# A change to a kernel

A Trainium2 kernel in raw Bass. Each change is traced through the code before it is run; then its result is given, and at the end why.

## The inputs

The reference program's inputs, by name, type and shape:

~~~text
x: float32 [2, 512, 512]
ctx_1024: float32 [2, 8192, 512]
mask_SxS2_bk0: bool [512, 8192]
L0_xattn_Wq: float32 [512, 512]
L0_xattn_bq: float32 [512]
L0_xattn_Wk: float32 [512, 512]
L0_xattn_bk: float32 [512]
L0_xattn_Wv: float32 [512, 512]
L0_xattn_bv: float32 [512]
L0_attn_W_dq: float32 [512, 128]
L0_attn_W_uq: float32 [128, 512]
L0_attn_W_dkv: float32 [512, 128]
L0_attn_W_uk: float32 [128, 512]
L0_attn_W_uv: float32 [128, 512]
L0_attn_W_o: float32 [512, 512]
L0_ffn_sim_matrix: float32 [512, 16]
L0_ffn_gates: float32 [16]
L0_ffn_q_proj: float32 [16, 512, 128]
L0_ffn_k_proj: float32 [16, 512, 128]
L0_ffn_v_proj: float32 [16, 512, 128]
L0_ffn_o_proj: float32 [16, 128, 512]
~~~

## The kernel

This version passes the check below. Parts that the changes do not touch are left out, as marked.

~~~python
from contextlib import ExitStack
import concourse.bass as bass
from concourse import mybir
F32 = mybir.dt.float32
F32R = mybir.dt.float32r
I32 = mybir.dt.int32
U8 = mybir.dt.uint8
ALU = mybir.AluOpType
ACT = mybir.ActivationFunctionType
AX = mybir.AxisListType
P = 128
B, S, D = 2, 512, 512
KEYS = 8192
NT = B * S // P
QT = S // P
DC = D // P
KB = 512
NB = KEYS // KB
KC = KB // P
NH, DK = 16, 32
DCQ = 128
E, H = 16, 128
EPS = 1e-5
BIG = 1e30
# ... lines 25 to 36 stand in the diff
        count[0] += 1
        ins.then_inc(sem, 1)
        eng.wait_ge(sem, count[0])
    return link
def apart(eng, waited):
    eng.sem_inc(waited, 1)
def layernorm_stats(dve, link, x, stats, mv, varp, rows_ready=None):
    for t in range(NT):
        if rows_ready is not None:
            rows_ready(t)
        link(dve.bn_stats(stats[:, t, :], x[:, t, :]))
    for t in range(NT):
        ins = dve.bn_aggr(mv[:, t, :], stats[:, t, :])
    link(ins)
# ... lines 51 to 57 stand in the diff
        mask = m.sb("mask_rows", [P, 2, KEYS], U8)
        wraw, wvraw = m.sb("wraw", [P, 2, DC, D]), m.sb("wv_raw", [P, DC, D])
        Mhi, Mlo = m.sb("M_hi", [P, DC, D], F32R), m.sb("M_lo", [P, DC, D], F32R)
        xnThi, xnTlo = m.sb("xnT_hi", [P, DC, B * S], F32R), m.sb("xnT_lo", [P, DC, B * S], F32R)
        brows, dot, colsum = m.sb("bias_rows", [P, 2, D]), m.sb("dot", [P, D]), m.sb("colsum", [P, 2 * DC])
        wgcol, bb = m.sb("g_bias", [P, DC]), m.sb("bb", [P, 1])
        chl = m.sb("wqbk_halves", [P, DC, 2], F32R)
        cpair, csum = m.sb("c_pair", [P, NT, 2]), m.sb("c_sum", [P, NT])
        stats, mv = m.sb("stats", [P, NT, 6]), m.sb("mv", [P, NT, 2])
        varp, std, rstd = (m.sb(n, [P, NT]) for n in ("varp", "std", "rstd"))
        red, act_f = m.sb("red", [P, QT, NB]), m.sb("act_f", [P, NB])
        lower, grid = m.sb("lower", [P, NB, NB]), m.sb("grid", [P, NB, NB])
        iota_i, iota, rank, number = m.sb("iota_i", [P, NB], I32), m.sb("iota", [P, NB]), m.sb("rank", [P, NB]), m.sb("number", [P, NB])
        order, total = m.sb("order", [P, NB]), m.sb("total", [P, 1])
        bv, bv_in = m.sb("bv_rows", [P, D]), m.sem("bv_in")
        x_in, b_in, wv_in = m.sem("x_in"), m.sem("b_in"), m.sem("wv_in")
        w_in = [m.sem("wq_in"), m.sem("wk_in")]
        mask_in = [m.sem("mask_in0"), m.sem("mask_in1")]
        ones_set, ident_set = m.sem("ones_set"), m.sem("ident_set")
        pool_step, dve_step = m.sem("a_pool_step"), m.sem("a_dve_step")
        var_ready, std_ready, xn_ready = m.sem("var_ready"), m.sem("std_ready"), m.sem("xn_ready")
        w_turned, w_hi, w_lo = m.sem("w_turned"), m.sem("w_hi"), m.sem("w_lo")
        x_turned, x_hi, x_lo = m.sem("x_turned"), m.sem("x_hi"), m.sem("x_lo")
        m_ready, m_hi, m_lo = m.sem("m_ready"), m.sem("m_hi"), m.sem("m_lo")
        bias_ready, chl_ready = m.sem("g_bias_ready"), m.sem("chl_ready")
        g_ready, g_hi, g_lo, c_ready = m.sem("g_ready"), m.sem("g_hi_ready"), m.sem("g_lo_ready"), m.sem("c_ready")
        red_ready, any_ready = m.sem("red_ready"), m.sem("any_ready")
        halves = ((0, 0), (1, 0), (0, 1))
        with nc.Block() as block:
            @block.sync
            def _(sp):
                sp.dma_start(wraw[:, 0], io["Wq"].rearrange("(c p) e -> p c e", p=P)).then_inc(w_in[0], 16)
                sp.dma_start(x[:], io["x"].rearrange("b (t p) d -> p (b t) d", p=P)).then_inc(x_in, 16)
                sp.dma_start(wraw[:, 1], io["Wk"].rearrange("(c p) e -> p c e", p=P)).then_inc(w_in[1], 16)
                for i, n in enumerate(("bq", "bk")):
                    sp.dma_start(brows[:, i], io[n].rearrange("(a d) -> a d", a=1).to_broadcast([P, D])).then_inc(b_in, 16)
                sp.dma_start(bv[:], io["bv"].rearrange("(a d) -> a d", a=1).to_broadcast([P, D])).then_inc(bv_in, 16)
                for t in range(QT):
                    if t == 2:
                        sp.dma_start(wvraw[:], io["Wv"].rearrange("(c p) e -> p c e", p=P)).then_inc(wv_in, 16)
                    if t >= 2:
                        sp.wait_ge(red_ready, t - 1)
                    sp.dma_start(mask[:, t % 2], io["mask"].rearrange("(t p) k -> t p k", p=P)[t]).then_inc(mask_in[t % 2], 16)
                for i, n in enumerate(("dq", "dkv")):
                    sp.dma_start(T["dqkv"][:, i], io[n].rearrange("(c p) e -> p c e", p=P)).then_inc(T["weights_in"], 16)
                for n in ("uq", "uk", "uv"):
                    sp.dma_start(T[n][:], io[n]).then_inc(T["weights_in"], 16)
            @block.gpsimd
            def _(pool):
                link = chained(pool, pool_step)
                link(pool.memset(ident[:], 0.0))
                pool.affine_select(out=ident[:], in_=ident[:], compare_op=ALU.not_equal, fill=1.0, base=0,
                                   pattern=[[-1, P]], channel_multiplier=1).then_inc(ident_set, 1)
                link(pool.memset(lower[:], 0.0))
                link(pool.affine_select(out=lower[:], in_=lower[:], compare_op=ALU.is_ge, fill=1.0, base=0,
                                        pattern=[[-1, NB], [1, NB]], channel_multiplier=0))
                link(pool.iota(iota_i[:], pattern=[[1, NB]], base=0, channel_multiplier=0))
                pool.tensor_copy(iota[:], iota_i[:]).then_inc(ones_set, 1)
                pool.wait_ge(xn_ready, NT)
                pool.wait_ge(bv_in, 16)
                link(pool.tensor_tensor(x[:], x[:], bv[:].unsqueeze(1).to_broadcast([P, NT, D]), ALU.add))
                pool.wait_ge(wv_in, 16)
                link(pool.tensor_copy(T["Wvhi"][:], wvraw[:]))
                pool.tensor_tensor(T["Wvlo"][:], wvraw[:], T["Wvhi"][:].bitcast(F32), ALU.subtract).then_inc(pool_step, 1)
            @block.scalar
            def _(act):
                def weights_hi(i):
                    act.wait_ge(w_turned, i + 1)
                    act.copy(wThi[:, i // 2, (i % 2) * 512:(i % 2) * 512 + 512], ps[:, i % 2]).then_inc(w_hi, 1)
                for i in range(DC):
                    weights_hi(i)
                act.wait_ge(var_ready, 1)
                act.activation(std[:], varp[:], ACT.Sqrt).then_inc(std_ready, 1)
                for i in range(DC, 2 * DC):
                    weights_hi(i)
                for i in range(DC):
                    act.wait_ge(m_ready, i + 1)
                    act.activation(Mhi[:, i], ps[:, 2 + i % 2], ACT.Copy, scale=XSCALE).then_inc(m_hi, 1)
                    for t in (2 * i, 2 * i + 1):
                        act.wait_ge(x_turned, t + 1)
                        act.copy(xnThi[:, :, t * P:(t + 1) * P], ps[:, t % 2].rearrange("p (c r) -> p c r", c=DC)).then_inc(x_hi, 1)
                act.wait_ge(bias_ready, 1)
                for i in range(2 * DC):
                    half, j = divmod(i, DC)
                    act.wait_ge(g_ready, i + 1)
                    act.activation(T["ghi"][:, j, half * 512:half * 512 + 512], ps[:, 5 + i % 2], ACT.Identity,
                                   bias=wgcol[:, j:j + 1], scale=1.0).then_inc(g_hi, 1)
            @block.vector
            def _(dve):
# ... lines 147 to 168 left out
                def dots(which):
                    for j in range(DC):
                        link(dve.tensor_tensor_reduce(out=dot[:], in0=wraw[:, 1 - which, j], in1=brows[:, which], scale=1.0,
                                                      scalar=0.0, op0=ALU.mult, op1=ALU.add,
                                                      accum_out=colsum[:, which * DC + j:which * DC + j + 1]))
# ... lines 174 to 196 left out
                def g_low(i):
                    half, j = divmod(i, DC)
                    at = slice(half * 512, half * 512 + 512)
# ... lines 200 to 219 left out
                link(dve.tensor_reduce(order[:], grid[:], AX.X, ALU.add))
                link(dve.memset(T["live"][:], 0))
                link(dve.tensor_copy(T["live"][:, 0:NB], order[:]))
# ... lines 223 to 228 left out
            def _(pe):
                pe.wait_ge(ident_set, 1)
                for i in range(2 * DC):
                    w, e = divmod(i, DC)
# ... lines 233 to 259 left out
                for i in range(2 * DC):
                    half, j = divmod(i, DC)
                    if j == 0:
                        pe.wait_ge(x_lo, (half + 1) * QT)
# ... lines 264 to 271 left out
                    for d in range(DC):
                        for a, b in halves:
                            ins = pe.matmul(ps[:, 5 + i % 2], M[a][:, d, j * P:(j + 1) * P],
                                            xT[b][:, d, half * 512:half * 512 + 512], start=n == 0, stop=n == 3 * DC - 1)
# ... lines 276 to 278 left out
                for t in range(NT):
                    for d in range(DC):
                        for a, h in enumerate((xnThi, xnTlo)):
# ... lines 282 to 284 left out
def cross_attention(nc, T, io):
    with ExitStack() as ctx:
        m = Mem(nc, ctx)
# ... lines 288 to 328 left out
        with nc.Block() as block:
            @block.sync
            def _(sp):
# ... lines 332 to 334 left out
                context = io["ctx"].rearrange("s (b k p) d -> s b p k d", k=KC, p=P)
                masks = io["mask"].rearrange("(t p) (b k) -> b p t k", p=P, k=KB)
                def load(r):
                    b = sp.value_load(live[0:1, bass.ds(r, 1)], min_val=0, max_val=NB - 1)
                    first = isinstance(r, int)
                    for s in range(B):
                        if not first:
                            sp.wait_ge(turned[s], r * DC + DC)
                            apart(sp, T["waited"])
                            sp.wait_ge(split[s], r * 2 + 2)
                            apart(sp, T["waited"])
                        sp.dma_start(raw[:, s], context[s, b]).then_inc(ctx_in[s], 16)
                        if s == 0:
                            if not first:
                                sp.wait_ge(bias_ready, r + 1)
                                apart(sp, T["waited"])
                            sp.dma_start(mask[:], masks[b]).then_inc(mblk_in, 16)
                load(0)
                count = taken(sp, load)
# ... lines 354 to 530 left out
def latents(nc, T, io):
    with ExitStack() as ctx:
        m = Mem(nc, ctx)
# ... lines 534 to 551 left out
        GROUPS = [(which, c, half) for half in range(2) for which in range(2) for c in range(DC)]
        def columns(c_row):
            return xnT[:].rearrange("p t d -> p (t d)").rearrange("p (c r) -> p c r", c=DC)[:, :, c_row * P:(c_row + 1) * P]
        with nc.Block() as block:
            @block.gpsimd
            def _(pool):
                pool.wait_ge(T["weights_in"], T["weights_total"])
                for n, w in enumerate(("uq", "uk", "uv")):
# ... lines 560 to 563 left out
            def _(act):
# ... lines 565 to 580 left out
                for i in range(4):
                    half, which = divmod(i, 2)
                    act.wait_ge(l_ready, i + 1)
                    act.copy(lhi[:, which, half * 512:half * 512 + 512], ps[:, 6 + i % 2]).then_inc(lhi_ready, 1)
                for n, (which, c, half) in enumerate(GROUPS):
                    act.wait_ge(qk_ready, n + 1)
                    act.copy(T["qkT"][which][0][:, c, half * 512:half * 512 + 512], ps[:, n % 4]).then_inc(qk_hi, 1)
# ... lines 588 to 592 left out
            def _(dve):
# ... lines 594 to 620 left out
                for i in range(4):
                    half, which = divmod(i, 2)
                    at = slice(half * 512, half * 512 + 512)
                    dve.wait_ge(lhi_ready, i + 1)
                    dve.tensor_tensor(llo[:, which, at], ps[:, 6 + i % 2], lhi[:, which, at].bitcast(F32),
                                      ALU.subtract).then_inc(llo_ready, 1)
                for n, (which, c, half) in enumerate(GROUPS):
                    at = slice(half * 512, half * 512 + 512)
                    dve.wait_ge(qk_hi, n + 1)
                    dve.tensor_tensor(T["qkT"][which][1][:, c, at], ps[:, n % 4], T["qkT"][which][0][:, c, at].bitcast(F32),
                                      ALU.subtract).then_inc(qk_lo, 1)
            @block.tensor
            def _(pe):
                def turn_acc(t):
                    if t >= 2:
                        pe.wait_ge(a_lo, t - 1)
                    for d in range(DC):
                        ins = pe.transpose(ps[:, t % 2, d * P:(d + 1) * P], acc[:, t, d * P:(d + 1) * P], ident[:])
                    ins.then_inc(a_turned, 1)
                def turn_norm(t):
                    pe.wait_ge(xn_ready, t + 1)
                    if t >= 2:
                        pe.wait_ge(x_copied, t - 1)
                    for d in range(DC):
                        ins = pe.transpose(ps[:, 4 + t % 2, d * P:(d + 1) * P], xn[:, t, d * P:(d + 1) * P], ident[:])
                    ins.then_inc(x_turned, 1)
                turn_acc(0)
                for t in range(NT):
                    if t + 1 < NT:
                        turn_acc(t + 1)
                    pe.wait_ge(a_lo, t + 1)
                    if t >= 2:
                        pe.wait_ge(x_ready, t - 1)
                    aT, wv, n = (aThi, aTlo), (T["Wvhi"], T["Wvlo"]), 0
                    for d in range(DC):
                        for a, b in halves:
                            ins = pe.matmul(ps[:, 2 + t % 2], aT[a][:, t % 2, d], wv[b][:, d], start=n == 0,
                                            stop=n == 3 * DC - 1)
                            n += 1
                    ins.then_inc(v_ready, 1)
                    if t >= 2:
                        turn_norm(t - 2)
                turn_norm(NT - 2)
                turn_norm(NT - 1)
                pe.wait_ge(T["weights_in"], T["weights_total"])
                for i in range(4):
                    half, which = divmod(i, 2)
                    pe.wait_ge(x_copied, (half + 1) * QT)
                    if i >= 2:
                        pe.wait_ge(llo_ready, i - 1)
                    for d in range(DC):
                        at = slice(d * B * S + half * 512, d * B * S + half * 512 + 512)
                        ins = pe.matmul(ps[:, 6 + i % 2], T["dqkv"][:, which, d], xnT[:].rearrange("p t d -> p (t d)")[:, at],
                                        start=d == 0, stop=d == DC - 1)
                    ins.then_inc(l_ready, 1)
                pe.wait_ge(w_split, 6)
                l = (lhi, llo)
                for n, (which, c, half) in enumerate(GROUPS):
                    pe.wait_ge(llo_ready, 2 * half + which + 1)
                    if n >= 4:
                        pe.wait_ge(qk_lo, n - 3)
                    for k, (a, b) in enumerate(halves):
                        ins = pe.matmul(ps[:, n % 4], (whi, wlo)[a][which][:, c * P:(c + 1) * P],
                                        l[b][:, which, half * 512:half * 512 + 512], start=k == 0, stop=k == 2)
                    ins.then_inc(qk_ready, 1)
                    if n % 2:
                        t = n // 2
                        pe.wait_ge(llo_ready, 2 + 2 * (t // QT))
                        if t >= 2:
                            pe.wait_ge(val_copied, t - 1)
                        for k, (a, b) in enumerate(halves):
                            ins = pe.matmul(ps[:, 4 + t % 2], l[a][:, 1, t * P:(t + 1) * P], (whi, wlo)[b][2][:],
                                            start=k == 0, stop=k == 2)
                        ins.then_inc(val_ready, 1)
def heads(nc, T, io):
    HC = P // DK
    SC = float(DK) ** -0.5
    AHEAD = 2
    UNITS = [(b, g) for b in range(B) for g in range(3)]
    PARTS = (((0, 0, 0),), ((1, 512, 0),), ((3, 896, 0), (2, 1024, P)))
    SPAN = ((0, 512), (512, 384), (896, 384))
    COLUMN = {kt: at for part in PARTS for kt, at, _ in part}
# ... lines 703 to 709 stand in the diff
        q3 = [m.sb(f"q3_{j}", [3 * DK + 2, B * S], F32R) for j in range(HC)]
        k3 = [m.sb(f"k3_{j}", [3 * DK + 2, B * S], F32R) for j in range(HC)]
        pT = [m.sb(f"head_probsT{i}", [P, B, 1280])[:] for i in range(RING - 1)]
        pT.append(T["latent"][:].rearrange("p a d -> p (a d)").rearrange("p (b n) -> p b n", b=B))
        rmax = m.sb("head_max", [P, 2, NT])
        tri, closed_r, ident_r = m.sb("tri", [P, S]), m.sb("closed", [P, P], F32R), m.sb("ident_twice", [P, 2, P], F32R)
        mrow = [[m.sb(f"max_row_{h}{j}", [NT, P], F32R) for h in ("hi", "lo")] for j in range(2)]
        hb = m.sb("head_sum_rows", [P, 2, S])
        wraw, same = T["Wo"], m.sb("same", [P, HC * NT])
# ... lines 719 to 725 stand in the diff
        unit_ready, p_ready = m.sem("unit_ready"), m.sem("hp_ready")
        pv_ready, o_copied, l_copied = m.sem("hpv_ready"), m.sem("ho_copied"), m.sem("hl_copied")
        ROW, UNIT, TURN, PV = 0, 2, 5, 6
# ... lines 729 to 769 stand in the diff
                link(pool.tensor_copy(same[:], ident[:, 0:HC * NT]))
                for c in range(1, NH // HC):
                    link(pool.tensor_tensor(same[:], same[:], ident[:, c * HC * NT:(c + 1) * HC * NT], ALU.add))
                link(pool.tensor_copy(T["place"][:].rearrange("p t (k e) -> p t k e", e=DK),
                                      same[:].rearrange("p (k t) -> p t k", t=NT).unsqueeze(3).to_broadcast([P, NT, HC, DK])))
                def sums(pair, b):
                    s = pair * B + b
                    pool.wait_ge(l_copied, s + 1)
                    for i in range(2):
                        h = 2 * pair + i
# ... lines 780 to 787 stand in the diff
            def _(pe):
                def row(h, t):
# ... lines 790 to 796 stand in the diff
                              k3[j][0:3 * DK, b * S:b * S + (q + 1) * P], start=True, stop=True).then_inc(row_ready, 1)
                def turn_max(h):
                    pe.wait_ge(row_read, (h + 1) * NT)
                    if h >= 1:
                        pe.wait_ge(max_lo, h)
                    pe.transpose(ps[0:NT, TURN, 0:P], rmax[:, h % 2], ident[:]).then_inc(max_turned, 1)
                def unit(h, v):
                    j, (b, g) = h % HC, UNITS[v]
                    if v == 0:
                        pe.wait_ge(max_in[j], (h // HC + 1) * 32)
                    n = h * NU + v
                    if n >= 3:
                        pe.wait_ge(p_ready, n - 2)
                    for kt, _, col in PARTS[g]:
                        w, k0 = S - kt * P, b * S + kt * P
                        pe.matmul(ps[:, UNIT + g, col:col + w], k3[j][:, k0:k0 + P], q3[j][:, k0:k0 + w],
                                  start=col == 0, stop=False, skip_group_check=True)
                    n = len(PARTS[g])
                    pe.matmul(ps[:, UNIT + g, 0:n * P], closed_r[:], ident_r[:, 0:n].rearrange("p n q -> p (n q)"), start=False,
                              stop=True, skip_group_check=True).then_inc(unit_ready, 1)
                def value(pair, b, tiles):
                    s = pair * B + b
                    if 0 in tiles:
                        pe.wait_ge(p_ready, (2 * pair + 1) * NU + (b + 1) * 3)
                        if s >= 2:
                            pe.wait_ge(o_copied, s - 1)
                            pe.wait_ge(l_copied, s - 1)
                    v0, l0 = 2 * (pair % 2), 2 - 2 * (pair % 2)
                    for kt in tiles:
                        w, at = S - kt * P, COLUMN[kt]
                        for quarter, i, ones in ((v0, 0, 0), (v0 + 1, 1, 0), (l0, 0, 1), (l0 + 1, 1, 1)):
                            h = 2 * pair + i
                            lhsT = T["ones"][:, 0:DK] if ones else T["v"][:, b * QT + kt, h * DK:(h + 1) * DK]
                            ins = pe.matmul(ps[quarter * DK:(quarter + 1) * DK, PV + s % 2, kt * P:S], lhsT,
                                            pT[h % RING][:, b, at:at + w], start=kt == 0, stop=kt == QT - 1)
                    if QT - 1 in tiles:
                        ins.then_inc(pv_ready, 1)
                for t in range(NT):
                    row(0, t)
                row(1, 0)
                row(1, 1)
                turn_max(0)
                for t in range(2, NT):
                    row(1, t)
                pe.wait_ge(ones_set, HC)
                pe.wait_ge(tri_set, 3)
                for k in range(NH + 2):
                    def rows(*ts):
                        if k + AHEAD < NH:
                            for t in ts:
                                row(k + AHEAD, t)
                    def units(*vs):
                        if k < NH:
                            for v in vs:
                                unit(k, v)
                    def values(*tiles):
                        if k >= 2:
                            value((k - 2) // 2, k % 2, tiles)
                    rows(0, 1)
                    if k + 1 < NH:
                        turn_max(k + 1)
                    units(0)
                    rows(2)
                    units(1)
                    values(0, 1)
                    rows(3)
                    units(2)
                    rows(4)
                    units(3)
                    values(2, 3)
                    rows(5)
                    units(4)
                    rows(6, 7)
                    units(5)
            @block.scalar
            def _(act):
                def max_high(h):
                    act.wait_ge(max_turned, h + 1)
                    if h >= 2:
                        act.wait_ge(max_in[(h - 2) % HC], ((h - 2) // HC + 1) * 32)
                    act.activation(mrow[h % 2][0][:], ps[0:NT, TURN, 0:P], ACT.Copy, scale=-1.0).then_inc(max_hi, 1)
                def probs(h, v):
                    b, g = UNITS[v]
                    at, n = SPAN[g]
                    act.wait_ge(unit_ready, h * NU + v + 1)
# ... lines 882 to 886 left out
                def output(pair, b):
                    s = pair * B + b
                    v0, l0 = 2 * (pair % 2) * DK, (2 - 2 * (pair % 2)) * DK
                    act.wait_ge(pv_ready, s + 1)
                    act.copy(oT[v0:v0 + 2 * DK, pair // 2, b * S:(b + 1) * S], ps[v0:v0 + 2 * DK, PV + s % 2]).then_inc(o_copied, 1)
                    if s >= 2:
                        act.wait_ge(sums_in[s % 2], 32 * (s // 2))
                    act.copy(hb[l0:l0 + 2 * DK, s % 2], ps[l0:l0 + 2 * DK, PV + s % 2]).then_inc(l_copied, 1)
                for j in range(HC):
                    act.copy(k3[j][3 * DK:3 * DK + 2].rearrange("a (t p) -> a t p", p=P),
                             T["ones"][3 * DK:3 * DK + 2].unsqueeze(1).to_broadcast([2, NT, P])).then_inc(ones_set, 1)
                max_high(0)
                for k in range(NH + 2):
                    if k + 1 < NH:
                        max_high(k + 1)
                    for v in range(NU if k < NH else 0):
# ... lines 903 to 905 left out
                    if k >= NH:
                        output((k - 2) // 2, k % 2)
            @block.vector
            def _(dve):
# ... lines 910 to 924 left out
                for h in range(1, NH):
# ... lines 926 to 930 left out
                max_low(NH - 1)
def experts(nc, T, io):
    Q3 = 3 * H
    with ExitStack() as ctx:
        m = Mem(nc, ctx)
# ... lines 936 to 953 left out
        L, L2, key, sel1, sel2, put, on, g, ex = (m.sb(n, [P, NT, E]) for n in (
            "logits", "logits2", "key", "sel1", "sel2", "put", "on", "gated", "gate_exp"))
# ... lines 956 to 977 left out
        with nc.Block() as block:
# ... lines 979 to 1054 left out
            def _(dve):
# ... lines 1056 to 1058 left out
                dve.reciprocal(inv[:], T["sums"][:]).then_inc(inv_ready, 1)
# ... lines 1060 to 1128 left out
                for logits, sel in ((L, sel1), (L2, sel2)):
# ... lines 1130 to 1132 left out
                    if sel is sel1:
# ... lines 1134 to 1136 left out
                    if sel is sel1:
# ... lines 1138 to 1153 left out
                with dve.Fori(1, E // 2 + 1) as r:
                    for n in range(U):
                        j, t = divmod(n, NT)
# ... lines 1157 to 1161 left out
            def _(pe):
# ... lines 1163 to 1216 left out
                with pe.Fori(1, E // 2 + 1) as r:
                    for n in range(U):
                        j, t = divmod(n, NT)
# ... lines 1220 to 1232 left out
def expert_attention(nc, T, io, out):
# ... lines 1234 to 1237 left out
    with ExitStack() as ctx:
        m = Mem(nc, ctx)
        ps, x, ident, w, y = T["ps"], T["x"], T["ident"], T["w"], T["y"]
        qkT = m.sb("qkT", [P, 2, B * S])
# ... lines 1242 to 1251 left out
        unit_ready, added, set_aside, aside_added = (m.sem(n) for n in ("unit_ready", "unit_added", "set_aside", "aside_added"))
# ... lines 1253 to 1257 left out
        dves = [n + 1 - a for n, a in enumerate(acts)]
# ... lines 1259 to 1267 left out
        with nc.Block() as block:
# ... lines 1269 to 1276 left out
            def _(pe):
                def turn_qk(b):
                    for which in range(2):
                        if b == 1:
                            pe.wait_ge(qk_copied, which + 1)
                        for k in range(QT):
                            ins = pe.transpose(ps[:, UNIT + which, k * P:(k + 1) * P], y[:, b * QT + k, which * H:(which + 1) * H], ident[:])
                        ins.then_inc(qk_turned, 1)
                def round_(i, part):
                    if part == 0 and i < NT:
# ... lines 1287 to 1293 left out
                        pe.matmul(ps[:, SCORE + i % 2], qkT[:, 0, i * P:(i + 1) * P], qkT[:, 1, b * S:(b + 1) * S],
# ... lines 1295 to 1318 left out
                def unit(n):
# ... lines 1320 to 1328 left out
                    for i, (a, b) in enumerate(((ohi, T["ohi"]), (olo, T["ohi"]), (ohi, T["olo"]))):
                        ins = pe.matmul(ps[:, UNIT + n % 3], a[:, t], b[:, e], start=i == 0, stop=i == 2)
                    ins.then_inc(unit_ready, 1)
                schedule(round_, unit)
            @block.scalar
            def _(act):
                def copy_qk(b):
                    for which in range(2):
                        act.wait_ge(qk_turned, 2 * b + which + 1)
                        act.copy(qkT[:, which, b * S:(b + 1) * S], ps[:, UNIT + which]).then_inc(qk_copied, 1)
# ... lines 1339 to 1357 left out
                def unit(n):
                    t, e = UNITS[n]
                    if by_act[n]:
                        act.wait_ge(unit_ready, n + 1)
                        if t >= 2 and e == 1:
                            act.wait_ge(aside_added, (t - 1) * (NA - 1))
                        act.activation(aside[:, t % 2, e // ASIDE], ps[:, UNIT + n % 3], ACT.Copy,
                                       scale=w[:, t, e:e + 1]).then_inc(set_aside, 1)
                schedule(round_, unit)
            @block.gpsimd
            def _(pool):
                def unit(n):
                    t, e = UNITS[n]
                    if by_act[n] and e >= ASIDE:
                        k, i = e // ASIDE, t % 2
                        pool.wait_ge(set_aside, acts[n])
                        if k == 1:
                            if t >= 2:
                                pool.wait_ge(x_ready, t - 1)
                            pool.tensor_tensor(aside_sum[:, i], aside[:, i, 0], aside[:, i, 1], ALU.add).then_inc(aside_added, 1)
                        else:
                            pool.wait_ge(aside_added, (t - i) * (NA - 1) + 2 * (k - 2) + i + 1)
                            pool.tensor_tensor(aside_sum[:, i], aside_sum[:, i], aside[:, i, k], ALU.add).then_inc(aside_added, 1)
                schedule(lambda i, part: None, unit)
            @block.vector
            def _(dve):
                last_add = {}
                def round_(i, part):
                    if part == 0 and i < NT:
                        dve.wait_ge(s_ready, i + 1)
                        dve.tensor_reduce(rmax[:, i:i + 1], ps[:, SCORE + i % 2], AX.X, ALU.max).then_inc(dve_step, 1)
                        dve.wait_ge(dve_step, i + 1)
                        dve.tensor_scalar(nb[:, i:i + 1], rmax[:, i:i + 1], -SC, None, ALU.mult).then_inc(nb_ready, 1)
                    if part == 2 and 2 <= i <= NT + 1:
                        u = i - 2
                        dve.wait_ge(p_ready, u + 1)
                        dve.reciprocal(rinv[:, u:u + 1], rsum[:, u:u + 1]).then_inc(r_ready, 1)
                        dve.wait_ge(r_ready, u + 1)
                        dve.wait_ge(pv_ready, u + 1)
                        dve.tensor_scalar(o[:, u], ps[:, PV, 0:H], rinv[:, u:u + 1], None, ALU.mult).then_inc(o_ready, 1)
                    if part == 3 and i >= 3:
                        u = i - 3
                        dve.wait_ge(o_hi, u + 1)
                        dve.tensor_tensor(olo[:, u], ps[:, TURN, 0:P], ohi[:, u].bitcast(F32), ALU.subtract).then_inc(o_lo, 1)
                def other_experts(t):
                    dve.wait_ge(added, last_add[t])
                    dve.wait_ge(aside_added, (t - t % 2) * (NA - 1) + 2 * (NA - 2) + t % 2 + 1)
                    dve.tensor_tensor(x[:, t], x[:, t], aside_sum[:, t % 2], ALU.add).then_inc(x_ready, 1)
                def unit(n):
                    t, e = UNITS[n]
                    if not by_act[n]:
                        dve.wait_ge(unit_ready, n + 1)
                        if e > 0:
                            dve.wait_ge(added, last_add[t])
                        dve.scalar_tensor_tensor(out=x[:, t], in0=ps[:, UNIT + n % 3], scalar=w[:, t, e:e + 1], in1=x[:, t],
                                                 op0=ALU.mult, op1=ALU.add).then_inc(added, 1)
                        last_add[t] = dves[n]
                    if e == 3 and t % 2 and t >= 3:
                        other_experts(t - 3)
                        other_experts(t - 2)
                schedule(round_, unit)
                other_experts(NT - 2)
                other_experts(NT - 1)
def program(nc, io, out):
    with ExitStack() as ctx:
        m = Mem(nc, ctx)
        T = {"ps": ctx.enter_context(nc.psum_tensor("ps", [P, 8, 512], F32))}
        T["x"] = m.sb("x", [P, NT, D])
        T["ident"] = m.sb("ident", [P, P])
        T["ones"] = m.sb("ones", [P, P])
        T["waited"] = m.sem("waited")
        T["weights_in"], T["weights_total"] = m.sem("weights_in"), 5 * 16
        T["acc"] = m.sb("acc", [P, NT, D])
        T["Wvhi"], T["Wvlo"] = m.sb("Wv_hi", [P, DC, D], F32R), m.sb("Wv_lo", [P, DC, D], F32R)
        T["Wohi"], T["Wolo"] = T["Wvhi"], T["Wvlo"]
        T["sums"], T["place"] = m.sb("head_sums", [P, P]), m.sb("place", [P, NT, P], F32R)
        with ExitStack() as early:
            m = Mem(nc, early)
            T["m_run"], T["l_run"] = m.sb("m_run", [P, NT]), m.sb("l_run", [P, NT])
            latent_weights = m.sb("latent_weights", [P, 5, D])
            T["dqkv"] = latent_weights[:, 0:2].rearrange("p i (c e) -> p i c e", e=DCQ)
            T["uq"], T["uk"], T["uv"] = (latent_weights[:, 2 + i] for i in range(3))
            with ExitStack() as front:
                m = Mem(nc, front)
# ... lines 1442 to 1448 stand in the diff
            T["qkT"] = [[m.sb(f"{n}T_{h}", [P, DC, B * S], F32R) for h in ("hi", "lo")] for n in ("q", "k")]
            latents(nc, T, io)
            T["Wo"], T["latent"] = latent_weights[:, 0:DC], latent_weights
            heads(nc, T, io)
        with ExitStack() as late:
            m = Mem(nc, late)
            T["xnhi"], T["xnlo"] = m.sb("xn3T_hi", [P, DC, B * S], F32R), m.sb("xn3T_lo", [P, DC, B * S], F32R)
            T["ohi"], T["olo"] = m.sb("O_hi", [P, E, D], F32R), m.sb("O_lo", [P, E, D], F32R)
            T["w"], T["y"] = m.sb("w", [P, NT, E]), T["acc"][:, :, 0:3 * H]
            experts(nc, T, io)
            expert_attention(nc, T, io, out)
_INS = {"x": "x", "ctx": "ctx_1024", "mask": "mask_SxS2_bk0", "Wq": "L0_xattn_Wq", "bq": "L0_xattn_bq",
        "Wk": "L0_xattn_Wk", "bk": "L0_xattn_bk", "Wv": "L0_xattn_Wv", "bv": "L0_xattn_bv", "dq": "L0_attn_W_dq",
        "uq": "L0_attn_W_uq", "dkv": "L0_attn_W_dkv", "uk": "L0_attn_W_uk", "uv": "L0_attn_W_uv", "Wo": "L0_attn_W_o",
        "sim": "L0_ffn_sim_matrix", "gates": "L0_ffn_gates", "qp": "L0_ffn_q_proj", "kp": "L0_ffn_k_proj",
        "vp": "L0_ffn_v_proj", "op": "L0_ffn_o_proj"}
def kernel(**inputs):
    import numpy as _np
    import concourse.bacc as _bacc
    from concourse import mybir as _mybir
    from concourse.bass_utils import run_bass_kernel_spmd as _run
    nc = _bacc.Bacc("TRN2", target_bir_lowering=False, num_devices=1)
    arrays, io = {}, {}
    for name, key in _INS.items():
        a = _np.ascontiguousarray(inputs[key])
        arrays[f"in_{name}_dram"] = a
        dt = U8 if a.dtype == _np.bool_ else _mybir.dt.from_np(a.dtype)
        io[name] = nc.dram_tensor(f"in_{name}_dram", a.shape, dt, kind="ExternalInput").ap()
    out = nc.dram_tensor("out_dram", (B, S, D), _mybir.dt.from_np(_np.dtype("float32")), kind="ExternalOutput").ap()
    program(nc, io, out)
    r = _run(nc, [arrays], core_ids=[0])
    return r.results[0]["out_dram"]
~~~

## The check

Each version is built for the chip and then run in the instruction-level simulator with its race detector on. The run must end, and the outputs must be finite and agree with the reference within bounds. A version can fail by a data race, a semaphore race, a deadlock, NaN or inf, wrong values, a read of memory that it has not written, or a refusal by the build. The simulator fills memory that was never written with NaN and refuses most reads of bytes that still belong to an earlier tile.

## Change 1, to the kernel above

~~~diff
--- before.py
+++ after.py
@@ -25,12 +25,15 @@
 LOWEST = -3e38
 XSCALE = float(D) ** -0.5
 class Mem:
-    def __init__(self, nc, ctx):
-        self.nc, self.ctx = nc, ctx
+    def __init__(self, nc, ctx, used=None):
+        self.nc, self.ctx, self.used = nc, ctx, used
     def sb(self, name, shape, dt=F32):
         return self.ctx.enter_context(self.nc.sbuf_tensor(name, shape, dt))
     def sem(self, name):
-        return self.ctx.enter_context(self.nc.semaphore(name))
+        if self.used is None:
+            return self.ctx.enter_context(self.nc.semaphore(name))
+        self.used.append(self.nc.alloc_semaphore(name=name))
+        return self.used[-1]
 def chained(eng, sem):
     count = [0]
     def link(ins):
@@ -51,7 +54,7 @@
     return dve.tensor_scalar(varp[:], mv[:, :, 1], EPS, None, ALU.add)
 def queries(nc, T, io):
     with ExitStack() as ctx:
-        m = Mem(nc, ctx)
+        m = Mem(nc, ctx, T["front_sems"])
         ps, x, ident = T["ps"], T["x"], T["ident"]
         wThi, wTlo = T["ghi"], T["glo"]
         xn = T["acc"]
@@ -703,7 +706,7 @@
     NU = len(UNITS)
     RING = 3
     PAIRS = NH // 2
-    LOADS = 6 * 16
+    LOADS = 3 * 16
     with ExitStack() as ctx:
         m = Mem(nc, ctx)
         ps, ident = T["ps"], T["ident"]
@@ -719,7 +722,7 @@
         oT = T["acc"][:].rearrange("p t d -> p (t d)").rearrange("p (c r) -> p c r", c=DC)
         pool_step, tri_set, wo_in, wo_split = m.sem("d_pool_step"), m.sem("tri_set"), m.sem("wo_in"), m.sem("wo_split")
         ones_set, sums_in = m.sem("k_ones_set"), [m.sem("sums_in0"), m.sem("sums_in1")]
-        qk_in = [m.sem(f"qk_in{j}") for j in range(HC)]
+        q_in, k_in = ([m.sem(f"{n}_in{j}") for j in range(HC)] for n in "qk")
         max_in = [m.sem(f"max_in{j}") for j in range(HC)]
         row_ready, row_read, max_turned = m.sem("row_ready"), m.sem("row_read"), m.sem("max_turned")
         max_hi, max_lo = m.sem("max_hi"), m.sem("max_lo")
@@ -729,41 +732,48 @@
         with nc.Block() as block:
             @block.sync
             def _(sp):
-                order = ((0, 0, 1), (0, 1, 0))
-                def load(h):
+                def load_q(h):
                     c, j = divmod(h, HC)
                     if h >= HC:
                         sp.wait_ge(unit_ready, (h - HC + 1) * NU)
-                    for which in range(2):
-                        for i in range(3):
-                            src = T["qkT"][which][order[which][i]][j * DK:(j + 1) * DK, c]
-                            sp.dma_start((q3, k3)[which][j][i * DK:(i + 1) * DK].bitcast(F32),
-                                         src.bitcast(F32)).then_inc(qk_in[j], 16)
+                    for i, half in enumerate((0, 0, 1)):
+                        sp.dma_start(q3[j][i * DK:(i + 1) * DK].bitcast(F32),
+                                     T["qkT"][0][half][j * DK:(j + 1) * DK, c].bitcast(F32)).then_inc(q_in[j], 16)
                 def max_rows(h):
                     j = h % HC
                     sp.wait_ge(max_lo, h + 1)
                     for i in range(2):
                         sp.dma_start(q3[j][3 * DK + i:3 * DK + i + 1].bitcast(F32),
                                      mrow[h % 2][i][:].bitcast(F32)).then_inc(max_in[j], 16)
-                load(0)
+                load_q(0)
                 sp.dma_start(wraw[:], io["Wo"].rearrange("(c p) e -> p c e", p=P)).then_inc(wo_in, 16)
-                load(1)
-                load(2)
+                load_q(1)
+                load_q(2)
                 max_rows(0)
                 for k in range(NH):
+                    if k + AHEAD + 1 < NH:
+                        load_q(k + AHEAD + 1)
                     if k + 1 < NH:
                         max_rows(k + 1)
-                    if k + AHEAD + 1 < NH:
-                        load(k + AHEAD + 1)
             @block.gpsimd
             def _(pool):
                 link = chained(pool, pool_step)
+                def load_k(h):
+                    c, j = divmod(h, HC)
+                    if h >= HC:
+                        pool.wait_ge(unit_ready, (h - HC + 1) * NU)
+                    for i, half in enumerate((0, 1, 0)):
+                        pool.dma_start(k3[j][i * DK:(i + 1) * DK].bitcast(F32),
+                                       T["qkT"][1][half][j * DK:(j + 1) * DK, c].bitcast(F32)).then_inc(k_in[j], 16)
+                load_k(0)
                 link(pool.memset(tri[:], 0.0))
                 pool.affine_select(out=tri[:, S - P:S], in_=tri[:, S - P:S], compare_op=ALU.is_ge, fill=-BIG, base=0,
                                    pattern=[[-1, P]], channel_multiplier=1).then_inc(tri_set, 1)
                 pool.wait_ge(tri_set, 1)
                 pool.tensor_copy(closed_r[:], tri[:, S - P:S]).then_inc(tri_set, 1)
                 pool.tensor_copy(ident_r[:], ident[:].unsqueeze(1).to_broadcast([P, 2, P])).then_inc(tri_set, 1)
+                for h in range(1, HC):
+                    load_k(h)
                 pool.wait_ge(wo_in, 16)
                 link(pool.tensor_copy(T["Wohi"][:], wraw[:]))
                 pool.tensor_tensor(T["Wolo"][:], wraw[:], T["Wohi"][:].bitcast(F32), ALU.subtract).then_inc(wo_split, 1)
@@ -780,8 +790,11 @@
                         row = (2 - 2 * (pair % 2) + i) * DK
                         at = h * NT + b * QT
                         pool.dma_start(T["sums"][at:at + QT], hb[row:row + 1, s % 2]).then_inc(sums_in[s % 2], 16)
-                for s in range(PAIRS * B):
-                    sums(s // B, s % B)
+                for k in range(1, NH + 3):
+                    if HC <= k + AHEAD + 1 < NH:
+                        load_k(k + AHEAD + 1)
+                    if k >= 3:
+                        sums((k - 3) // B, (k - 3) % B)
                 for half in sums_in:
                     pool.wait_ge(half, 16 * NH * B // 2)
             @block.tensor
@@ -790,7 +803,8 @@
                     j, b, q = h % HC, t // QT, t % QT
                     n = h * NT + t
                     if t == 0:
-                        pe.wait_ge(qk_in[j], (h // HC + 1) * LOADS)
+                        pe.wait_ge(q_in[j], (h // HC + 1) * LOADS)
+                        pe.wait_ge(k_in[j], (h // HC + 1) * LOADS)
                     if n >= 2:
                         pe.wait_ge(row_read, n - 1)
                     pe.matmul(ps[:, ROW + t % 2, 0:(q + 1) * P], q3[j][0:3 * DK, t * P:(t + 1) * P],
@@ -1442,7 +1456,9 @@
                 T["ghi"], T["glo"] = m.sb("g_hi", [P, DC, B * S], F32R), m.sb("g_lo", [P, DC, B * S], F32R)
                 T["c"] = m.sb("c", [P, NT])
                 T["live"] = m.sb("live", [P, NB + 2], I32)
+                T["front_sems"] = []
                 queries(nc, T, io)
+                nc.clear_and_free_semaphores(T["front_sems"])
                 cross_attention(nc, T, io)
             m = Mem(nc, early)
             T["v"] = m.sb("v", [P, NT, D])
~~~

### Trace

1. The hunks, in order.
- `Mem` gains `used`. With it, `sem` calls `alloc_semaphore` and appends to a list.
- `queries` uses that list, so its semaphores (`x_in`, `w_in`, `mask_in`, `pool_step`, `red_ready` and so on) outlive its `ExitStack`.
- `LOADS` goes from 96 to 48.
- `qk_in[4]` becomes `q_in[4]` and `k_in[4]`, four semaphores more.
- SP keeps the `q3` loads, places them before `max_rows` in each trip, and drops the `k3` loads.
- Pool gains `load_k` into `k3[j]`, once before `tri`, three times before `wo_in`, and then inside a loop with `sums`.
- PE `row` waits on both semaphores.
- `program` calls `nc.clear_and_free_semaphores` between `queries` and `cross_attention`.

2. Contents of the loads. The old order was `((0, 0, 1), (0, 1, 0))`. The new q order is `(0, 0, 1)` and the new k order is `(0, 1, 0)`, with the same destinations `i * DK:(i + 1) * DK` and the same source `[j * DK:(j + 1) * DK, c]`. For h=5, c=1 and j=1, so partitions 32:64 of chunk 1 go to rows 0:96 of buffer 1. Every row of the row product keeps its partner, so the values are unchanged.

3. Legality of Pool as issuer. Source and destination are both SBUF viewed as F32, so there is no cast, and there is no transpose. Each DMA moves 32 partitions of 1024 contiguous floats, with the partition in dim 0. Descriptor counts are small. The Trainium skill's DMA page allows plain copies from GpSimd. DVE two-port modes may delay descriptor generation, which costs time, not correctness.

4. Counts. Each load is three DMAs of 16, giving 48. `row(h, 0)` waits `(h // HC + 1) * 48` on both. For h=0 that is 48, for h=4 it is 96, for h=15 it is 192. Four loads per j end exactly at 192. Can increments of load h+4 meet the wait of load h? Load h+4 first waits `unit_ready >= (h+1)*6`, and PE reaches those increments only after `row(h,0)` passed its wait. Two loads never share a semaphore in flight. The three DMAs of one load do share it, but the only wait is for their full sum.

5. First readers and writers of `k3`. ACT writes rows 96:98 and Pool's DMA writes rows 0:96, so they are disjoint. `row` reads 0:96 after `k_in`. `unit` reads all 98 rows after `ones_set` reaches 4 and after those rows. `T["qkT"]` was written in `latents`, in the previous Block, as it was for SP's loads.

6. Overwriting `k3` and `q3`. `load_k(h)` and `load_q(h)` for h>=4 wait `unit_ready >= (h-3)*6`, the last unit of head h-4. PE issues the rows of head h-4 earlier, in trip h-6. Matmuls complete in program order by the TensorE page, so those reads are over too.

7. SP's new order. Trip k does `load_q(k+3)`, with wait `unit_ready >= 6k`, then `max_rows(k+1)`. Can this lock?
- k=0: `load_q(3)` has no wait, then `max_rows(1)`.
- k=1: wait 6. Head 0's units need `max_rows(0)`, already issued. Then `max_rows(2)`.
- k=7: wait 42, the units of head 6, whose `max_rows(6)` went out at k=5. Rows of head 9, needed in PE trip 7, come from `load_q(9)` at SP trip 6, wait 36.
- k=12: `load_q(15)`, wait 72. Then k=13 and 14 do only `max_rows(14)` and `max_rows(15)`.
From SP, PE's units of head k need `max_rows(k)` and, for the rows of head k+2 that stand before them, `load_q(k+2)`, both issued in SP trip k-1 or before the loop. No cycle.

8. Do the `max_rows` writes to `q3[j]` rows 96:98 still follow the units of head h-4? `max_rows(4)` runs at k=3, after wait 18, and needs 6. `max_rows(14)` needs head 10, which is 66, and 72 is held. `max_rows(15)` needs head 11, exactly 72, and 72 is held. The last one is tight but covered.

9. Pool's loop, k from 1 to 18. `HC <= k+3 < NH` gives k=1..12, loading heads 4..15. `load_k(0)` and `range(1, HC)` give 0..3. `sums` runs for k=3..18, s=0..15, equal to `PAIRS * B = 16`.
- k=1: waits 6 units. Before it Pool waits `wo_in`, whose DMA SP issues right after `load_q(0)`. Loads 1..3 have no waits.
- k=3: `load_k(6)` waits 18, then `sums(0,0)` waits `l_copied >= 1`, from PE trip 2. The rows of head 6 are needed in PE trip 4.
- k=8: `load_k(11)` waits 48, `sums` s=5 waits 6 outputs, value of PE trip 7. Head 12 loads at k=9 and is needed in PE trip 10.

10. Can ACT lock through `sums_in`? Output s waits for sums s-2, issued at Pool trip s+1 after `unit_ready >= 6(s+1)`, i.e. head s done. Output s belongs to trip s+2, where head s is already finished. The ACT lines that place outputs among the units are left out. With that trip assignment no cycle arises. The final `pool.wait_ge(half, 16 * NH * B // 2)` is 256 per semaphore: 16 values of s, two DMAs each, half to each semaphore, 16*16=256. It closes.

11. The DMA's interaction with `chained`: `load_k` increments only `k_in`, so the count in `pool_step` stays exact. `wraw` aliases `T["latent"]`, used as the third `pT`. The split of `wraw` comes after loads without waits. The guard before `probs(2, 0)` lies in left-out lines that the change does not alter.

12. The semaphore list. Before the call, the `nc.Block()` of `queries` has closed. Waits that cover DMA increments there: `w_in`, `x_in`, `b_in` feed left-out waits, `bv_in` and `wv_in` are waited by Pool, masks by left-out DVE lines. The five latent-weight DMAs may still be in flight, but they increment `T["weights_in"]`, made by the outer `Mem` and not in the list. So clearing does not lose a later wait on 80. `pool_step`'s last increment, by the `T["Wvlo"]` subtraction, depends on the Block's end for its order.

13. Is the clear ordered with the next users? If a freed number is given to `ctx_in[0]` in `cross_attention`, SP's `load(0)` could increment it right after the Block starts. No barrier is printed between the clear and the next Block. Whether the call itself, or Block entry, orders all engines, and which number the allocator gives next, is not printed; the Trainium skill does not say. A C fault is therefore possible here but does not follow from the printed lines. A zero value in the freed numbers is what the clear supplies.

14. Limits. Four semaphores more in `heads` are set against the whole `queries` set returned, so the 256 limit is eased. SBUF is unchanged.

15. Weighing. The head pipeline closes in data, counts and order, the tightest access being `max_rows(15)` into `q3[3]`, closed by SP's earlier `unit_ready` wait of 72 in `load_q(15)`. The one open risk is a semaphore race at `nc.clear_and_free_semaphores(T["front_sems"])` against the first increments of `cross_attention`. The forecast is a pass, with C the likeliest failure.

Verdict before the run: it passes the check (chance of passing: 66 in 100).

### Result

The version failed with a semaphore race.

~~~text
SemaphoreRace: SP (I-657) increments semaphore 102:ctx_in0 from 0 to 16 but is not ordered after Pool (I-653), which cleared it: on hardware the increment may land before that and be discarded.
~~~

## Trying a fix

Step 13 found it: Pool's I-653 is the clear from `nc.clear_and_free_semaphores`, and SP's I-657 raises `ctx_in[0]` (semaphore 102) from 0 to 16. A repair can hold every engine behind Pool's clear, with an all-engine barrier right after the call.

~~~diff
--- before.py
+++ after.py
@@ -1460,4 +1460,5 @@
                 queries(nc, T, io)
                 nc.clear_and_free_semaphores(T["front_sems"])
+                nc.all_engine_barrier()
                 cross_attention(nc, T, io)
             m = Mem(nc, early)
~~~

Every engine, SP included, now meets Pool after its clear and before the first instruction of `cross_attention`, so no increment of a reused number can precede it. The barrier stands outside the Blocks and takes no part in the head pipeline. What remains is a fault later in the run that this one hid, chiefly in the reordered loads of `heads`, whose counts close in the trace. A pass is likely. Chance of passing: 85 in 100.

The patched version passed the check.

The run confirms that an order of all engines after Pool's clear is enough and that no second fault in `heads` lay behind it; the patched version was not run on a chip. The patch cures the fault and keeps the whole change. It gives up any overlap between the clear and the first instructions of `cross_attention`.

## Why change 1 failed

The rule comes from the message: an increment must be ordered after the clear of the same semaphore number. Nothing that SP executes in `cross_attention` before that increment waits for Pool, and program order in Python orders nothing between two engines.

The kernel before the change took these semaphores with `self.ctx.enter_context(self.nc.semaphore(name))`, had no such call between the two phases, and passed. What that context manager does with a number at its exit is not printed.

A chip is exposed too. The Trainium skill's DMA page wants a DMA's semaphore at 0 on first use. A discarded increment would leave a wait on `ctx_in[0]` unmet.

The trace in hindsight. Step 13 named the right call and even `ctx_in[0]`, then let the point drop because an order inside the call or at Block entry was possible. The engines are ordered only by semaphores, so an order had to be shown, and none is printed. Step 15 then ranked a pass above the only unclosed access.

Step 10 puts the sums of s-2 at Pool trip s+1, which is right, but its `unit_ready >= 6(s+1)` holds there only up to s=11, since `load_k` is not called after k=12. Step 6's "trip h-6" does not fit h=4 and 5, whose rows precede the loop. Step 14 says the limit of 256 is eased because the `queries` set is returned, but the old `ExitStack` of `queries` also closed before `cross_attention`, so the printed code shows no such gain. None of these slips changes the result.

To carry over. When a change clears and frees semaphores between two phases, check that every increment of whichever semaphore gets a freed number is ordered after the clearing engine's instruction, above all a DMA issued without a prior wait.
